# A change to a kernel

A Trainium2 kernel in raw Bass. Each change is traced through the code before it is run; then its result is given, and at the end why.

## The inputs

The reference program's inputs, by name, type and shape:

~~~text
x: float32 [16, 128, 128]
ctx_1024: float32 [16, 128, 128]
L0_xattn_Wq: float32 [16, 128, 64]
L0_xattn_Wk: float32 [16, 128, 64]
L0_xattn_Wv: float32 [16, 128, 64]
L0_xattn_Wo: float32 [1024, 128]
L0_ffn_w_gate: float32 [352, 128]
L0_ffn_w_up: float32 [352, 128]
L0_ffn_w_down: float32 [128, 352]
L1_xattn_Wq: float32 [128, 1024]
L1_xattn_Wk: float32 [128, 1024]
L1_xattn_Wv: float32 [128, 1024]
L1_xattn_Wk_ip: float32 [128, 1024]
L1_xattn_Wv_ip: float32 [128, 1024]
L1_xattn_Wo: float32 [1024, 128]
L1_xattn_bo: float32 [128]
L1_ffn_rw1: float32 [128, 512]
L1_ffn_rb1: float32 [512]
L1_ffn_rw2: float32 [512, 8]
L1_ffn_rb2: float32 [8]
L1_ffn_w1: float32 [8, 128, 512]
L1_ffn_b1: float32 [8, 512]
L1_ffn_w2: float32 [8, 512, 128]
L1_ffn_b2: float32 [8, 128]
~~~

## The kernel

This version passes the check below. Parts that the changes do not touch are left out, as marked.

~~~python
import math
from contextlib import ExitStack
import concourse.bass as bass
from concourse import mybir
ALU = mybir.AluOpType
ACT = mybir.ActivationFunctionType
AX_X = mybir.AxisListType.X
F32 = mybir.dt.float32
F32R = mybir.dt.float32r
I32 = mybir.dt.int32
U32 = mybir.dt.uint32
P = 128
B, S, D = 16, 128, 128
H, HD = 16, 64
INNER = H * HD
PAIR = 2
GROUPS = B // PAIR
HB = 4
BLOCKS = H // HB
STEPS = BLOCKS * 2
TILES = HB * HD // P
TEXT = 77
FF = 352
FT = [(0, 128), (128, 128), (256, FF - 256)]
QB = 16
# ... lines 26 to 38 left out
def build_program(nc, x, ctx_in, L0_Wq, L0_Wk, L0_Wv, L0_Wo, w_gate, w_up, w_down,
# ... lines 40 to 42 left out
    def sem(name):
        return keep.enter_context(nc.semaphore(name))
    def sbuf(name, shape, dt=F32, mem=None):
        return (mem or keep).enter_context(nc.sbuf_tensor(name, shape, dt))
    def psum_banks(names, mem):
        return [mem.enter_context(nc.psum_tensor(n, [P, 512], F32)) for n in names]
    with keep:
# ... lines 50 to 65 left out
        mem = ExitStack()
# ... lines 67 to 69 left out
        causal = sbuf("causal", [P, S], F32, mem)
# ... lines 71 to 76 left out
        mem = ExitStack()
# ... lines 78 to 88 left out
        mem = ExitStack()
# ... lines 90 to 99 left out
        dnT = sbuf("dnT", [P, len(FT), D], F32, mem)
        over = ExitStack()
        fw_raw = sbuf("fw_raw", [P, 2, len(FT), P], F32, over)
        dw_raw = sbuf("dw_raw", [P, FF], F32, over)
        over.close()
        silu_h = sbuf("silu_h", [P, PAIR, FF], F32, mem)
        hqT = sbuf("hqT", [P, PAIR, len(FT), S], F32, mem)
        mem.close()
        w2_sb = sbuf("w2_sb", [P, E, KT_HID, D], F32)
        ffn_rest = sbuf("ffn_rest", [P, FFN_REST])
        gatesT = big_raw[0:E, 0:B * S].rearrange("e (b s) -> e b s", b=B)
        gates_dram = nc.dram_tensor("gates_scratch", (E, B, S), F32, kind="Internal").ap()
        mem = ExitStack()
        rstd = sbuf("rstd", [P, B], F32, mem)
        stats = sbuf("stats", [P, B, 6], F32, mem)
        mean_var = sbuf("mean_var", [P, B, 2], F32, mem)
        w_raw = [sbuf(f"w_raw{i}", [P, INNER], F32, mem) for i in range(3)]
        ctx_sb = sbuf("ctx_sb", [P, B, D], F32, mem)
        xn_sb = [sbuf(f"xn_sb{i}", [P, QUAD, D], F32, mem) for i in range(2)]
        mem.close()
        mem = ExitStack()
        QT = [sbuf(f"QT{i}", [P, TILES, PAIR, S], F32, mem) for i in range(2)]
        KT = [sbuf(f"KT{i}", [P, TILES, PAIR, S], F32, mem) for i in range(2)]
        V = [sbuf(f"V{i}", [P, PAIR, HB * HD], F32, mem) for i in range(2)]
        scores = [sbuf(f"scores{i}", [P, HB, S], F32, mem) for i in range(4)]
        probs = [sbuf(f"probs{i}", [P, HB, S], F32, mem) for i in range(2)]
        probsT = [sbuf(f"probsT{i}", [P, HB, S], F32, mem) for i in range(4)]
        headsT = sbuf("headsT", [P, PAIR, TILES, S], F32, mem)
        st_hi = [sbuf(f"st_hi{i}", [P, PAIR, S], F32R, mem) for i in range(2)]
        st_lo = [sbuf(f"st_lo{i}", [P, PAIR, S], F32R, mem) for i in range(2)]
        neg_max = sbuf("neg_max", [P, 4, 2, HB], F32, mem)
        sums = sbuf("sums", [P, 4, 2, HB], F32, mem)
        rsums = sbuf("rsums", [P, 4, 2, HB], F32, mem)
        mem.close()
        mem = ExitStack()
        hid_hi = [sbuf(f"hid_hi{i}", [P, QUAD, S], F32R, mem) for i in range(KT_HID)]
        hid_lo = [sbuf(f"hid_lo{i}", [P, QUAD, S], F32R, mem) for i in range(KT_HID)]
        gate_bc = sbuf("gate_bc", [P, E, QUAD, S], F32, mem)
        gated = big_raw[:, B * S:B * S + QUAD * S]
        gatesT_q = big_raw[0:E, B * S + QUAD * S:B * S + 2 * QUAD * S]
        accT = sbuf("accT", [P, QUAD, S], F32, mem)
        logits = sbuf("logits", [P, B, E], F32, mem)
        top_val = sbuf("top_val", [P, B, E], F32, mem)
        top_idx = sbuf("top_idx", [P, B, E], U32, mem)
        idx_f = sbuf("idx_f", [P, B, TOPK], F32, mem)
        gate_p = sbuf("gate_p", [P, 4, B], F32, mem)
        pick = sbuf("pick", [P, TOPK, B, E], F32, mem)
        gates = sbuf("gates", [P, B, E], F32, mem)
        mem.close()
        mem = ExitStack()
# ... lines 150 to 156 stand in the diff
        mem.close()
        mem = ExitStack()
        pm_h = psum_banks(["pm_h0", "pm_h1"], mem)
        pm_y = psum_banks(["pm_y0", "pm_y1"], mem)
        pm_b, pm_l = psum_banks(["pm_b", "pm_l"], mem)
        pm_y += psum_banks(["pm_y2", "pm_y3"], mem)
        mem.close()
        s_x = [sem(f"x_loaded{q}") for q in range(QUADS)]
        s_ctx = [sem(f"ctx_loaded{q}") for q in range(QUADS)]
        s_w0 = [sem(f"w0_loaded{i}") for i in range(3)]
        s_big1 = sem("l1_raw_loaded")
        s_small = sem("small_loaded")
        s_wo0 = sem("l0_wo_loaded")
        s_const = sem("constants")
        s_split0_hi = sem("l0_hi_ready")
        s_split0_lo = sem("l0_lo_ready")
        s_ctxp = sem("ctx_transposed")
        s_ctx_hi = sem("ctx_hi_ready")
        s_ctx_lo = sem("ctx_lo_ready")
        s_split1 = sem("l1_split")
        s_fz = sem("ffn_pad_zeroed")
        s_fw = [sem(f"ffn_w_loaded{i}") for i in range(3)]
        s_bigm = sem("moe_raw_loaded")
        s_w2 = sem("w2_loaded")
        s_splitm = sem("moe_split")
        s_out = sem("out_stored")
        s_bc = [sem(f"gates_of_expert_loaded{e}") for e in range(E)]
        class Chain:
            def __init__(self, eng, name):
                self.eng, self.sem, self.n = eng, sem(name), 0
            def rebase(self, n):
                self.n = n
            def mark(self, ins):
                ins.then_inc(self.sem, 1)
                self.n = self.n + 1
            def need(self):
                self.eng.wait_ge(self.sem, self.n)
            def link(self, ins):
                ins.then_inc(self.sem, 1)
                self.n = self.n + 1
                self.eng.wait_ge(self.sem, self.n)
        def wait_pos(eng, s, n):
            if not isinstance(n, int) or n > 0:
                eng.wait_ge(s, n)
        SS = {k: sem(k) for k in
              ("scores_ready", "masked", "shifted", "exp_ready", "sums_ready", "probs_ready", "pT_ready",
               "pT_copied", "heads_ready", "heads_copied", "out_ready", "x_updated", "q_ready", "k_ready",
               "v_ready", "q_copied", "k_copied", "v_copied", "ctx_staged", "max_ready", "sum_ready",
               "w_quant", "wT_ready", "w_hi", "w_lo", "centerA", "msA", "rstdA", "xq", "tA", "hiA", "loA", "gate",
               "tanh", "gate_read", "up", "h", "hq", "hT", "hT_copied", "down", "x_ffn", "centerC", "msC", "rstdC", "xnC",
               "tC", "hiC", "loC", "centerD", "msD", "rstdD", "xnD", "tD", "hiD", "loD")}
        NG = 2 * GROUPS
        SEGS = [[(0, S)], [(0, TEXT), (TEXT, S)]]
        def l1w(name):
            cols = slice(L1_W[name], L1_W[name] + INNER)
# ... lines 212 to 247 left out
        def trunk_tensor(pe):
            def project_q(m, g, hb, lay):
                wait_pos(pe, SS["k_copied"], m)
                bank = ps_proj[(3 * hb + 1) % 2]
                for t in range(TILES):
                    cols = slice((hb * TILES + t) * P, (hb * TILES + t + 1) * P)
                    ins = three_pass(pe, bank[:, t * 256:(t + 1) * 256], WQ[lay], cols,
                                     xnT_hi[:, bass.ds(g * PAIR, PAIR), :], xnT_lo[:, bass.ds(g * PAIR, PAIR), :])
                ins.then_inc(SS["q_ready"], 1)
            def project_k(m, g, hb, lay):
                wait_pos(pe, SS["v_copied"], m - 1)
                bank = ps_proj[(3 * hb) % 2]
                for t in range(TILES):
                    cols = slice((hb * TILES + t) * P, (hb * TILES + t + 1) * P)
                    for (k0, k1), w in zip(SEGS[lay], WK[lay]):
                        ins = three_pass(pe, bank[:, t * 256 + k0 * PAIR:t * 256 + k1 * PAIR], w, cols,
                                         ctxT_hi[:, bass.ds(g, 1), k0:k1, :], ctxT_lo[:, bass.ds(g, 1), k0:k1, :])
                ins.then_inc(SS["k_ready"], 1)
            def project_v(m, G, hb, lay, last):
                if hb == 0:
                    pe.wait_ge(SS["ctx_staged"], G + 1)
                pe.wait_ge(SS["q_copied"], m + 1 + (not last))
                bank = ps_proj[(3 * hb) % 2]
                cols = slice(hb * HB * HD, (hb + 1) * HB * HD)
                for bb in range(PAIR):
                    dst = bank[:, bb * 256:(bb + 1) * 256]
                    n = 0
                    for i, (w_hi, w_lo) in enumerate(WV[lay]):
                        for st, w in ((st_lo, w_hi), (st_hi, w_lo), (st_hi, w_hi)):
                            ins = nc.tensor.matmul(dst, st[i][:, bb, :], w[:, cols], start=(n == 0),
                                                   stop=(n == 3 * len(SEGS[lay]) - 1))
                            n += 1
                ins.then_inc(SS["v_ready"], 1)
            def slot(s, n, a, c, d):
                if s == 2 and c is not None:
# ... lines 283 to 285 left out
                    for b in range(PAIR):
                        for t, (r0, rn) in enumerate(FT):
# ... lines 288 to 292 left out
                    if isinstance(a, int) and a == 0:
                        pe.wait_ge(SS["w_lo"], 2)
                        pe.wait_ge(SS["w_hi"], 3)
                    wait_pos(pe, SS["h"], a)
                    wait_pos(pe, SS["loD"], a - 3)
                    for b in range(PAIR):
                        ins = nc.tensor.transpose(pf[0][:, b * S:(b + 1) * S], fx[:, b, :], ident[:, :])
                    ins.then_inc(SS["tA"], 1)
                if s == 3 and c is not None:
                    pe.wait_ge(SS["hT_copied"], PAIR * (c + 1))
                    for b in range(PAIR):
                        for t, (r0, rn) in enumerate(FT):
                            ins = nc.tensor.matmul(pf[1][:, b * D:(b + 1) * D], hqT[0:rn, b, t, :], dnT[0:rn, t, :],
                                                   start=(t == 0), stop=(t == len(FT) - 1))
                    ins.then_inc(SS["down"], 1)
                if s in (4, 6) and a is not None:
                    i = s // 2 - 2
                    if i == 0:
                        pe.wait_ge(SS["loA"], a + 1)
                        wait_pos(pe, SS["x_ffn"], a)
                    else:
                        pe.wait_ge(SS["gate_read"], a + 1)
                        wait_pos(pe, SS["loC"], a)
                    for b in range(PAIR):
                        dst = pf[b][:, 0:FF]
                        nc.tensor.matmul(dst, fqT_lo[:, b, :], guT_hi[:, i, :], start=True, stop=False)
                        nc.tensor.matmul(dst, fqT_hi[:, b, :], guT_lo[:, i, :], start=False, stop=False)
                        ins = nc.tensor.matmul(dst, fqT_hi[:, b, :], guT_hi[:, i, :], start=False, stop=True)
                    ins.then_inc(SS["gate"] if i == 0 else SS["up"], 1)
                if s == 5 and c is not None:
                    pe.wait_ge(SS["xnC"], c + 1)
                    if a is not None:
                        pe.wait_ge(SS["gate_read"], a + 1)
                    for b in range(PAIR):
                        ins = nc.tensor.transpose(pf[1][:, b * S:(b + 1) * S], fy[:, b, :], ident[:, :])
                    ins.then_inc(SS["tC"], 1)
                if s == 7 and d is not None:
                    pe.wait_ge(SS["xnD"], d + 1)
                    if a is not None:
                        pe.wait_ge(SS["h"], a + 1)
                    wait_pos(pe, SS["loD"], d)
                    for b in range(PAIR):
                        ins = nc.tensor.transpose(pf[0][:, b * S:(b + 1) * S], fz[:, b, :], ident[:, :])
                    ins.then_inc(SS["tD"], 1)
            def step(G, g, s, lay, prev, first=False, last=False, nxt=None, f=None):
                n = G * STEPS + s
                nxt = lay if nxt is None else nxt
                if s < STEPS:
                    hb, par = s // 2, s % 2
                    m = G * BLOCKS + hb
                    if par == 0:
                        pe.wait_ge(SS["q_copied"], m + 1)
                        pe.wait_ge(SS["k_copied"], m + 1)
                    l2 = prev if s < 2 else lay
                    if l2 == 0:
# ... lines 348 to 359 stand in the diff
                if s < STEPS:
                    if par == 1:
                        project_v(m, G, hb, lay, last and hb == BLOCKS - 1)
                    elif hb + 1 < BLOCKS:
                        project_q(m + 1, g, hb + 1, lay)
                        project_k(m + 1, g, hb + 1, lay)
                    elif not last:
                        if nxt != lay:
                            pe.wait_ge(s_split1, 2 * GROUPS)
                        if nxt == 1:
                            pe.wait_ge(SS["loC"], 1 if nxt != lay else g + 2)
                        project_q(m + 1, 0 if nxt != lay else g + 1, 0, nxt)
                        project_k(m + 1, 0 if nxt != lay else g + 1, 0, nxt)
                if first:
                    weights_transpose(pe, s)
                if s % STEPS in (0, 3, 5, 6, 7):
                    slot(s % STEPS, **f)
                if (s >= 2 or not first) and s - 2 < STEPS:
                    pe.wait_ge(SS["probs_ready"], n - 1)
                    wait_pos(pe, SS["pT_copied"], n - 2)
                    for j in range(HB):
                        ins = nc.tensor.transpose(ps_pT[:, j * S:(j + 1) * S], probs[s % 2][:, j, :], ident[:, :])
                    ins.then_inc(SS["pT_ready"], 1)
                if s % STEPS == 2:
                    slot(s % STEPS, **f)
                if s % 2 == 0 and (s >= 4 or not first) and s < STEPS + 4:
                    mr = G * BLOCKS + (s - 4) // 2
                    hr = ((s - 4) // 2) % BLOCKS
                    pe.wait_ge(SS["pT_copied"], n - 2)
                    pe.wait_ge(SS["v_copied"], mr + 1)
                    wait_pos(pe, SS["x_updated"], mr)
                    for bb in range(PAIR):
                        for t in range(TILES):
                            for par in range(2):
                                i = t * 2 + par
# ... lines 395 to 401 stand in the diff
                    hr = ((s - 5) // 2) % BLOCKS
                    lr = prev if s < 5 else lay
                    pe.wait_ge(SS["heads_copied"], mr + 1)
                    if first and s == 5:
                        pe.wait_ge(s_wo0, 16)
                    if isinstance(G, int) and G == GROUPS and s == 5:
                        pe.wait_ge(s_small, 16 * 8)
                    with_bias = hr == 0 and lr == 1
                    if with_bias:
                        nc.tensor.matmul(ps_heads[:, 0:PAIR * D], ones_row[:, :], bo2[:, :, :],
                                         start=True, stop=False, skip_group_check=True)
                    for bb in range(PAIR):
                        for t in range(TILES):
                            ins = nc.tensor.matmul(ps_heads[:, bb * D:(bb + 1) * D], headsT[:, bb, t, :],
                                                   Wo[lr][:, hr * TILES + t, :],
                                                   start=(t == 0 and not with_bias),
                                                   stop=(t == TILES - 1), skip_group_check=True)
                    ins.then_inc(SS["out_ready"], 1)
                if last and s == 1:
                    bias_transpose(pe)
                if STEPS <= s < STEPS + KT_HID:
                    router_tile(pe, 0, s - STEPS)
            project_q(0, 0, 0, 0)
            project_k(0, 0, 0, 0)
            pe.wait_ge(NS["lo"], QUADS)
            pe.wait_ge(s_ctx_lo, QUADS)
            pe.wait_ge(s_split0_lo, 3)
            trunk(pe, step)
            return slot
        def trunk_scalar(act):
            def copy_q(m, hb):
                act.wait_ge(SS["q_ready"], m + 1)
                nc.scalar.activation(QT[hb % 2][:, :, :, :].rearrange("p t b s -> p (t b s)"),
                                     ps_proj[(3 * hb + 1) % 2][:, :], ACT.Copy,
                                     scale=float(HD) ** -0.5).then_inc(SS["q_copied"], 1)
            def copy_k(m, hb):
                act.wait_ge(SS["k_ready"], m + 1)
                nc.scalar.activation(KT[hb % 2][:, :, :, :],
                                     ps_proj[(3 * hb) % 2][:, :].rearrange("p (t s b) -> p t b s", t=TILES, b=PAIR),
                                     ACT.Copy).then_inc(SS["k_copied"], 1)
            def mean_square(g, which, src, name):
                act.wait_ge(SS["center" + name], g + 1)
                wait_pos(act, SS["rstd" + name], 2 * g - 1)
                for b in range(PAIR):
                    ins = nc.scalar.activation(fsq[:, b, :], src[:, b, :], ACT.Square, scale=float(D) ** -0.5,
                                               accum_out=fms[:, which, b:b + 1])
                ins.then_inc(SS["ms" + name], 1)
            def high(g, bank, name):
                act.wait_ge(SS["t" + name], g + 1)
                nc.scalar.activation(xnT_hi[:, bass.ds(g * PAIR, PAIR), :],
# ... lines 452 to 485 left out
            def step(G, g, s, lay, prev, first=False, last=False, nxt=None, f=None):
                n = G * STEPS + s
                if s < STEPS:
                    hb, par = s // 2, s % 2
                    m = G * BLOCKS + hb
                    if par == 0 and (hb + 1 < BLOCKS or not last):
                        copy_q(m + 1, (hb + 1) % BLOCKS)
                early_slot(s % STEPS, **f)
                if s < STEPS:
                    if par == 0 and (hb + 1 < BLOCKS or not last):
                        copy_k(m + 1, (hb + 1) % BLOCKS)
                    if par == 1:
                        act.wait_ge(SS["v_ready"], m + 1)
                        wait_pos(act, SS["heads_ready"], m - 1)
                        nc.scalar.activation(V[hb % 2][:, :, :].rearrange("p b d -> p (b d)"),
                                             ps_proj[(3 * hb) % 2][:, :], ACT.Copy).then_inc(SS["v_copied"], 1)
                    if lay == 0:
                        act.wait_ge(SS["max_ready"], n + 1)
                        for j in range(HB):
                            ins = nc.scalar.activation(scores[s % 4][:, j, :], scores[s % 4][:, j, :], ACT.Exp,
                                                       bias=neg_max[:, s % 4, 0, j:j + 1])
                    else:
                        act.wait_ge(SS["shifted"], g * STEPS + s + 1)
                        ins = nc.scalar.activation(scores[s % 4][:, :, :], scores[s % 4][:, :, :], ACT.Exp)
                    ins.then_inc(SS["exp_ready"], 1)
                if first:
                    weights_high(act, s)
                slot(s % STEPS, **f)
                if (s >= 2 or not first) and s - 2 < STEPS:
                    act.wait_ge(SS["pT_ready"], n - 1)
                    wait_pos(act, SS["heads_ready"], G * BLOCKS + (s - 6) // 2 + 1)
                    nc.scalar.activation(probsT[(s - 2) % 4][:, :, :].rearrange("p h s -> p (h s)"),
                                         ps_pT[:, :], ACT.Copy).then_inc(SS["pT_copied"], 1)
                if s % 2 == 0 and (s >= 4 or not first) and s < STEPS + 4:
                    mr = G * BLOCKS + (s - 4) // 2
                    act.wait_ge(SS["heads_ready"], mr + 1)
                    wait_pos(act, SS["out_ready"], mr)
                    nc.scalar.activation(headsT[:, :, :, :].rearrange("p b t s -> p (b t s)"),
                                         ps_heads[:, :], ACT.Copy).then_inc(SS["heads_copied"], 1)
                if last and s == 1:
                    bias_copy(act)
                if s == STEPS - 1 and last:
                    nc.scalar.preload_act_table(ACT.Silu)
                if STEPS <= s < STEPS + KT_HID:
                    router_silu(act, 0, s - STEPS)
            nc.scalar.preload_act_table(ACT.Exp)
            copy_q(0, 0)
            copy_k(0, 0)
            trunk(act, step)
            early_slot(6, None, None, None, GROUPS - 1)
            return slot
        def trunk_vector(dve):
            chain, count = Chain(dve, "t_chain"), {}
            def update_x(mr, g):
                dve.wait_ge(SS["out_ready"], mr + 1)
                wait_pos(dve, SS["x_updated"], mr)
                xs = x_sb[:, bass.ds(g * PAIR, PAIR), :]
# ... lines 543 to 549 stand in the diff
                return v.rearrange("p (n a) -> p n a", a=1).broadcast_to([P, v.shape[-1], QB])
            def blocks(t, n):
                return t[:, 0:n].rearrange("p (n q) -> p n q", q=QB)
            def q_max(qs, src, n):
                chain.mark(nc.vector.tensor_reduce(qs[:, 2, 0:n // QB], src, AX_X, ALU.max,
                                                   apply_absolute_value=True))
            def q_inverse(qs, n):
                sc, inv, amax = (qs[:, i, 0:n // QB] for i in range(3))
                chain.need()
                chain.mark(nc.vector.tensor_scalar(sc, amax, 1.0 / 6.0, 1e-12, ALU.mult, ALU.max))
                chain.need()
                chain.mark(nc.vector.tensor_scalar(amax, sc, 1.0 + 2.0 ** -23, None, ALU.mult))
                chain.need()
                chain.mark(nc.vector.reciprocal(inv, amax))
            def q_divide(qs, dst, src):
                chain.need()
                chain.mark(nc.vector.tensor_tensor(dst, src, bc_q(qs[:, 1, 0:src.shape[1]]), ALU.mult))
            def q_exponent(xn, n):
                chain.need()
                chain.mark(nc.vector.tensor_scalar(q_c[:, 0:n].bitcast(I32), xn[:, 0:n].bitcast(I32), EXPONENT,
                                                   None, ALU.bitwise_and))
            def q_magic(n):
                chain.need()
                chain.mark(nc.vector.tensor_scalar(q_c[:, 0:n], q_c[:, 0:n], 1.0, MAGIC, ALU.max, ALU.mult))
            def q_round(xn, n):
                chain.need()
                chain.mark(nc.vector.tensor_tensor(xn[:, 0:n], xn[:, 0:n], q_c[:, 0:n], ALU.add))
            def q_back(xn, n):
                chain.need()
                chain.mark(nc.vector.tensor_tensor(xn[:, 0:n], xn[:, 0:n], q_c[:, 0:n], ALU.subtract))
            def q_scaled(qs, dst, src):
                chain.need()
                return nc.vector.tensor_tensor(dst, src, bc_q(qs[:, 0, 0:src.shape[1]]), ALU.mult)
            def quantise_weights(part):
                i, stage = divmod(part, 7)
                if stage == 0:
                    dve.wait_ge(s_fw[i], 16 * (1 if i == 2 else 2))
                if stage == 2 and i > 0:
                    dve.wait_ge(SS["w_quant"], i)
                n = FF if i == 2 else len(FT) * P
                src = dw_raw[:, :] if i == 2 else fw_raw[:, i, :, :].rearrange("p t n -> p (t n)")
                v, qs = src.rearrange("p (n q) -> p n q", q=QB), q_scale[i % 2]
                if stage == 0:
                    q_max(qs, v, n)
                if stage == 1:
                    q_inverse(qs, n)
                if stage == 2:
                    q_divide(qs, v, v)
                if stage == 3:
                    q_exponent(src, n)
                    q_magic(n)
                if stage == 4:
                    q_round(src, n)
                if stage == 5:
                    q_back(src, n)
                if stage == 6:
                    q_scaled(qs, v, v).then_inc(SS["w_quant"], 1)
            def row_sums(which, xs):
                chain.mark(nc.vector.tensor_reduce(fmean[:, which, :], xs, AX_X, ALU.add))
            def center(which, dst, xs, name):
                chain.need()
                nc.vector.scalar_tensor_tensor(out=dst[:, :, :], in0=bc_d(fmean[:, which, :]), scalar=-1.0 / D,
                                               in1=xs, op0=ALU.mult, op1=ALU.add).then_inc(SS["center" + name], 1)
# ... lines 613 to 627 left out
            def slot(s, part, n, a, c, d):
# ... lines 629 to 665 left out
                        q_scaled(q_scale[1], hv, blocks(q_xn, NH)).then_inc(SS["hq"], 1)
                if a is not None and at == (0, 3):
                    dve.wait_ge(SS["hiA"], a + 1)
                    nc.vector.tensor_tensor(fqT_lo[:, :, :],
                                            pf[0][:, 0:PAIR * S].rearrange("p (b s) -> p b s", b=PAIR),
                                            fqT_hi[:, :, :].bitcast(F32), ALU.subtract).then_inc(SS["loA"], 1)
                if c is not None:
                    if at == (3, 2):
                        dve.wait_ge(SS["down"], c + 1)
                        nc.vector.tensor_tensor(x_of(c), pf[1][:, 0:PAIR * D].rearrange("p (b d) -> p b d", b=PAIR),
                                                x_of(c), ALU.add).then_inc(SS["x_ffn"], 1)
                    if at == (3, 3):
                        dve.wait_ge(SS["x_ffn"], c + 1)
                    if at == (4, 0):
                        row_sums(1, x_of(c))
                        center(1, fy, x_of(c), "C")
                    if at == (4, 3):
                        scale_rows(c, 1, fy, "C").then_inc(SS["xnC"], 1)
                    if at == (5, 3):
                        low(c, pf[1], "C")
                if d is not None:
                    if at == (4, 3):
                        dve.wait_ge(SS["x_updated"], (GROUPS + d + 1) * BLOCKS)
                    if at == (5, 1):
                        row_sums(2, x_of(d))
                    if at == (5, 2):
                        center(2, fz, x_of(d), "D")
                    if at == (6, 2):
                        scale_rows(d, 2, fz, "D").then_inc(SS["xnD"], 1)
                    if at == (7, 3):
                        low(d, pf[0], "D")
                if a is not None:
                    if at == (4, 3):
                        dve.wait_ge(SS["tanh"], a + 1)
                        for b in range(PAIR):
                            ins = nc.vector.scalar_tensor_tensor(out=silu_h[:, b, :], in0=silu_h[:, b, :], scalar=1.0,
                                                                 in1=pf[b][:, 0:FF], op0=ALU.add, op1=ALU.mult)
                        ins.then_inc(SS["gate_read"], 1)
                    if at == (6, 3):
                        dve.wait_ge(SS["up"], a + 1)
                        dve.wait_ge(SS["gate_read"], a + 1)
                        for b in range(PAIR):
                            ins = nc.vector.scalar_tensor_tensor(out=silu_h[:, b, :], in0=silu_h[:, b, :], scalar=0.5,
                                                                 in1=pf[b][:, 0:FF], op0=ALU.mult, op1=ALU.mult)
                        ins.then_inc(SS["h"], 1)
                    if at == (6, 3):
                        dve.wait_ge(SS["h"], a + 1)
                    if at == (7, 0):
                        q_max(q_scale[1], hv, NH)
                    if at == (7, 1):
                        q_inverse(q_scale[1], NH)
                    if at == (7, 2):
                        q_divide(q_scale[1], blocks(q_xn, NH), hv)
            def step(G, g, s, lay, prev, first=False, last=False, nxt=None, f=None):
                n = G * STEPS + s
                def part(i):
                    if first and i > 0 and 2 + 3 * s + i < 21:
                        quantise_weights(2 + 3 * s + i)
                    if first and i == 0:
                        weights_low(dve, s)
                    slot(s % STEPS, i, **f)
                if s == 0:
                    if isinstance(G, int) and G == GROUPS + 1:
                        count["before"] = chain.n
                    if not isinstance(G, int) and lay == 1:
                        count["first"], count["round"] = chain.n, chain.n - count["before"]
                        chain.rebase((g - 2) * count["round"] + count["first"])
                    if isinstance(G, int) and G == NG - 3:
                        chain.rebase(count["first"] + (GROUPS - 5) * count["round"])
                if s % 2 == 0 and (s >= 6 or not first) and s < STEPS + 5:
                    if s >= 6:
                        update_x(G * BLOCKS + (s - 6) // 2, g)
                    else:
                        update_x(G * BLOCKS + (s - 6) // 2, GROUPS - 1 if prev != lay else g - 1)
# ... lines 740 to 756 stand in the diff
                if (s >= 1 or not first) and s - 1 < STEPS:
                    dve.wait_ge(SS["exp_ready"], n)
                    for i, (k0, k1) in enumerate(SEGS[before]):
                        ins = nc.vector.tensor_reduce(sums[:, p4, i, :], scores[p4][:, :, k0:k1], AX_X, ALU.add)
                    ins.then_inc(SS["sum_ready"], 1)
                part(1)
# ... lines 763 to 769 stand in the diff
                    dve.wait_ge(SS["sum_ready"], n)
                    nc.vector.reciprocal(rsums[:, p4, 0:len(SEGS[before]), :],
                                         sums[:, p4, 0:len(SEGS[before]), :]).then_inc(SS["sums_ready"], 1)
                part(2)
                part(3)
            setup_vector(dve, quantise_weights)
            trunk(dve, step)
            for s in (5, 6):
                for i in range(4):
                    slot(s, i, None, None, None, GROUPS - 1)
            return slot
        def trunk_gpsimd(pool):
            def stage(G, g, lay):
                for i, (k0, k1) in enumerate(SEGS[lay]):
                    for st, src in ((st_hi, ctxT_hi), (st_lo, ctxT_lo)):
                        ins = nc.gpsimd.tensor_copy(st[i][:, :, k0:k1],
                                                    src[:, bass.ds(g, 1), k0:k1, :].rearrange("p g s b -> p (g b) s"))
                ins.then_inc(SS["ctx_staged"], 1)
            def rstd_of(g, which, name):
                pool.wait_ge(SS["ms" + name], g + 1)
                nc.gpsimd.tensor_tensor(frstd[:, which, :], fms[:, which, :], eps_sb[:, :],
                                        ALU.add).then_inc(SS["rstd" + name], 1)
                pool.wait_ge(SS["rstd" + name], 2 * g + 1)
                nc.gpsimd.tensor_tensor(frstd[:, which, :], frstd[:, which, :], minus_half[:, 0:PAIR],
                                        ALU.pow).then_inc(SS["rstd" + name], 1)
            def slot(s, n, a, c, d):
                if s == 2 and n is not None:
                    rstd_of(n, 0, "A")
                if s == 4 and c is not None:
                    rstd_of(c, 1, "C")
                if s == 6 and d is not None:
                    rstd_of(d, 2, "D")
            def step(G, g, s, lay, prev, first=False, last=False, nxt=None, f=None):
                n = G * STEPS + s
                nxt = lay if nxt is None else nxt
                slot(s % STEPS, **f)
                if (s >= 1 or not first) and s - 1 < STEPS:
                    r = (s - 1) % 4
                    pool.wait_ge(SS["sums_ready"], n)
                    wait_pos(pool, SS["pT_ready"], n - 2)
                    for i, (k0, k1) in enumerate(SEGS[prev if s == 0 else lay]):
                        ins = nc.gpsimd.tensor_tensor(probs[(s - 1) % 2][:, :, k0:k1], scores[r][:, :, k0:k1],
                                                      rsums[:, r, i, :].rearrange("p (h a) -> p h a", a=1)
                                                      .broadcast_to([P, HB, k1 - k0]), ALU.mult)
                    ins.then_inc(SS["probs_ready"], 1)
                if lay == 0:
                    hi, lo, loaded, n_loads, split, per = l1_hi, l1_lo, s_big1, 5, s_split1, L1_COLS // GROUPS
                else:
                    hi, lo, loaded, n_loads, split, per = moe_hi, moe_lo, s_bigm, 2, s_splitm, MOE_COLS // GROUPS
                s_copy, s_low = ((1, 3), (5, 6))[lay]
                if s == s_copy:
                    if isinstance(g, int) and g == 0:
                        pool.wait_ge(loaded, 16 * n_loads)
                        if lay == 1:
# ... lines 824 to 831 left out
                if s == STEPS - 1 and not last:
                    pool.wait_ge(SS["v_ready"], (G + 1) * BLOCKS)
                    if nxt != lay:
# ... lines 835 to 837 left out
                    stage(G + 1, 0 if nxt != lay else g + 1, nxt)
# ... lines 839 to 845 left out
        RH = slice(0, HID)
        def expert_cols(e, k):
            return slice(HID + e * HID + k * P, HID + e * HID + (k + 1) * P)
# ... lines 849 to 857 left out
        def router_tile(pe, q, k):
            if isinstance(q, int) and q == 0:
                pe.wait_ge(s_splitm, 2 * GROUPS)
                pe.wait_ge(SS["shifted"], GROUPS * STEPS)
            wait_pos(pe, MS["r_silu"], q * KT_HID + k - 1)
            three_pass(pe, pm_h[k % 2][:, :], (moe_hi, moe_lo), slice(k * P, (k + 1) * P),
# ... lines 864 to 989 left out
        def moe_vector(dve, slot):
            for q in range(QUADS):
                dve.wait_ge(MS["lg"], (q + 1) * KT_HID)
                lq = logits[:, bass.ds(q * QUAD, QUAD), :]
                nc.vector.tensor_tensor(lq, pm_l[:, 0:QUAD * E].rearrange("p (b e) -> p b e", b=QUAD),
                                        rb2_bc[:, :].rearrange("p (a e) -> p a e", a=1).broadcast_to([P, QUAD, E]),
                                        ALU.add).then_inc(MS["lg_copied"], 1)
# ... lines 997 to 1013 left out
            def gate_values():
                dve.wait_ge(MS["exp"], 1)
                chain.link(nc.vector.tensor_scalar(gate_p[:, 0, :], gate_p[:, 1, :], 1.0, None, ALU.add))
# ... lines 1017 to 1019 left out
                def over_e(v):
                    return v.rearrange("p (b a) -> p b a", a=1).broadcast_to([P, B, E])
                for c in range(TOPK):
                    chain.link(nc.vector.tensor_tensor(
                        pick[:, c, :, :], over_e(idx_f[:, :, c]),
                        iota_e[:, :].rearrange("p (a e) -> p a e", a=1).broadcast_to([P, B, E]), ALU.is_equal))
                    chain.link(nc.vector.tensor_tensor(pick[:, c, :, :], pick[:, c, :, :], over_e(gate_p[:, 2 + c, :]),
                                                       ALU.mult))
                nc.vector.tensor_tensor(gates[:, :, :], pick[:, 0, :, :], pick[:, 1, :, :],
                                        ALU.add).then_inc(MS["gates"], 1)
# ... lines 1030 to 1051 left out
            def add(q, e):
                dve.wait_ge(MS["y_gated"], q * E + e + 1)
                acc = accT[:, :, :].rearrange("p b s -> p (b s)")
                nc.vector.tensor_tensor(acc, acc, gated[:, :], ALU.add).then_inc(MS["y_summed"], 1)
# ... lines 1056 to 1059 left out
            def finish(q):
                dve.wait_ge(MS["out_ready"], q + 1)
                xq = x_sb[:, bass.ds(q * QUAD, QUAD), :]
                nc.vector.tensor_tensor(xq, pm_l[:, :].rearrange("p (b d) -> p b d", b=QUAD), xq,
                                        ALU.add).then_inc(MS["x_final"], 1)
# ... lines 1065 to 1067 left out
            def terms(q, i, first):
                for e in range(E):
                    at = FIRST[e] if first and e in FIRST else (e + 1) * KT_HID - 1 + GATE_LAG
                    if e > 0 and i == at + 1:
                        add(q, e)
# ... lines 1073 to 1105 left out
        def quad(q):
            return slice(q * QUAD, (q + 1) * QUAD)
# ... lines 1108 to 1119 left out
        def weights_transpose(pe, s):
            if s in (2, 4):
                i = s // 2 - 1
                pe.wait_ge(SS["w_quant"], i + 1)
                for t, (r0, rn) in enumerate(FT):
                    ins = nc.tensor.transpose(pf[i][:, r0:r0 + rn], fw_raw[0:rn, i, t, :], ident[0:rn, 0:rn])
                ins.then_inc(SS["wT_ready"], 1)
            if s == 7:
                pe.wait_ge(SS["w_quant"], 3)
                pe.wait_ge(SS["w_lo"], 1)
                for t, (r0, rn) in enumerate(FT):
                    ins = nc.tensor.transpose(pf[0][0:rn, t * P:(t + 1) * P], dw_raw[:, r0:r0 + rn], ident[:, :])
                ins.then_inc(SS["wT_ready"], 1)
        def weights_high(act, s):
# ... lines 1134 to 1137 left out
            if s == 7:
                act.wait_ge(SS["wT_ready"], 3)
                for t, (r0, rn) in enumerate(FT):
# ... lines 1141 to 1163 left out
        def setup_vector(dve, quantise_weights):
            def statistics(q):
# ... lines 1166 to 1174 left out
                nc.vector.tensor_scalar(rstd[:, quad(q)], mean_var[:, quad(q), 1], EPS, None,
                                        ALU.add).then_inc(NS["stats"], 1)
# ... lines 1177 to 1200 left out
            for q, parts in enumerate(((0,), (1,), (2,), ())):
# ... lines 1202 to 1206 left out
        def load_gates(sp, q, e):
            sp.dma_start(gate_bc[:, e:e + 1, :, :],
                         gates_dram[e:e + 1, bass.ds(q * QUAD, QUAD), :].rearrange("(a e) b s -> a e b s", a=1)
                         .broadcast_to([P, 1, QUAD, S])).then_inc(s_bc[e], 16)
# ... lines 1211 to 1214 left out
        block = keep.enter_context(nc.Block())
        @block.sync
        def _(sp):
# ... lines 1218 to 1220 left out
            for i, w in enumerate((w_gate, w_up)):
# ... lines 1222 to 1230 left out
            for i, w in enumerate((L0_Wq, L0_Wk, L0_Wv)):
# ... lines 1232 to 1239 left out
            for bb in range(PAIR):
                sp.dma_start(bo2[:, bb, :], L1_bo.rearrange("(a n) -> a n", a=1)).then_inc(s_small, 16)
            sp.dma_start(rw2_sb[:, :, :], rw2.rearrange("(k p) e -> p k e", p=P)).then_inc(s_small, 16)
            sp.dma_start(rb2_bc[:, :], rb2.rearrange("(a e) -> a e", a=1).broadcast_to([P, E])).then_inc(s_small, 16)
# ... lines 1244 to 1266 left out
        def _(pool):
            nc.gpsimd.memset(ident[:, :], 0.0).then_inc(s_const, 1)
            nc.gpsimd.memset(fw_raw[:, :, 2, :], 0.0).then_inc(s_fz, 1)
            nc.gpsimd.memset(causal[:, :], 0.0)
# ... lines 1271 to 1280 left out
            nc.gpsimd.affine_select(out=causal[:, :], in_=causal[:, :], compare_op=ALU.is_ge, fill=NEG,
# ... lines 1282 to 1327 left out
~~~

## The check

Each version is built for the chip and then run in the instruction-level simulator with its race detector on. The run must end, and the outputs must be finite and agree with the reference within bounds. A version can fail by a data race, a semaphore race, a deadlock, NaN or inf, wrong values, a read of memory that it has not written, or a refusal by the build. The simulator fills memory that was never written with NaN and refuses most reads of bytes that still belong to an earlier tile.

## Change 1, to the kernel above

~~~diff
--- before.py
+++ after.py
@@ -150,7 +150,7 @@
         pn = psum_banks([f"pn{i}" for i in range(8)], mem)
         mem.close()
         mem = ExitStack()
-        ps_scores = psum_banks(["ps_s0", "ps_s1"], mem)
+        ps_scores = mem.enter_context(nc.psum_tensor("ps_s", [P, 2, 2, PAIR, S], F32))
         ps_proj = psum_banks(["ps_j0", "ps_j1"], mem)
         ps_pT, ps_heads = psum_banks(["ps_t", "ps_h"], mem)
         pf = psum_banks(["pf0", "pf1"], mem)
@@ -348,12 +348,11 @@
                         wait_pos(pe, SS["masked"], n - 1)
                     else:
                         wait_pos(pe, SS["shifted"], g * STEPS + s - 1)
-                    rows = slice(HD * par, HD * par + HD)
-                    for t in range(TILES):
-                        for bb in range(PAIR):
-                            j = t * PAIR + bb
-                            ins = nc.tensor.matmul(ps_scores[par][:, j * S:(j + 1) * S], QT[hb % 2][rows, t, bb, :],
-                                                   KT[hb % 2][rows, t, bb, :], start=True, stop=True)
+                    for bb in range(PAIR):
+                        for half in range(2):
+                            rows = slice(HD * half, HD * half + HD)
+                            ins = nc.tensor.matmul(ps_scores[:, half, par, bb, :], QT[hb % 2][rows, par, bb, :],
+                                                   KT[hb % 2][rows, par, bb, :], start=True, stop=True)
                     ins.then_inc(SS["scores_ready"], 1)
                 if s % STEPS in (1, 4):
                     slot(s % STEPS, **f)
@@ -395,7 +394,7 @@
                                 ins = nc.tensor.matmul(
                                     ps_heads[par * HD:(par + 1) * HD, (bb * TILES + t) * S:(bb * TILES + t + 1) * S],
                                     V[hr % 2][:, bb, i * HD:(i + 1) * HD],
-                                    probsT[(s - 4 + par) % 4][:, t * PAIR + bb, :], start=True, stop=True)
+                                    probsT[(s - 4 + t) % 4][:, par * PAIR + bb, :], start=True, stop=True)
                     ins.then_inc(SS["heads_ready"], 1)
                 if s % 2 == 1 and (s >= 5 or not first) and s < STEPS + 4:
                     mr = G * BLOCKS + (s - 5) // 2
@@ -543,7 +542,7 @@
                 nc.vector.tensor_tensor(xs, ps_heads[:, 0:PAIR * D].rearrange("p (b d) -> p b d", b=PAIR), xs,
                                         ALU.add).then_inc(SS["x_updated"], 1)
             def over_keys(v, width):
-                return v.rearrange("p (h a) -> p h a", a=1).broadcast_to([P, HB, width])
+                return v.rearrange("p (a b c) -> p a b c", a=2, c=1).broadcast_to([P, 2, PAIR, width])
             def bc_d(v):
                 return v.rearrange("p (b a) -> p b a", a=1).broadcast_to([P, PAIR, D])
             def bc_q(v):
@@ -740,17 +739,18 @@
                 if s < STEPS:
                     dve.wait_ge(SS["scores_ready"], n + 1)
                     wait_pos(dve, SS["probs_ready"], n - 3)
-                    sc = scores[s % 4]
-                    src = ps_scores[s % 2][:, :].rearrange("p (h s) -> p h s", h=HB)
+                    sc = scores[s % 4][:, :, :].rearrange("p (a b) s -> p a b s", a=2)
+                    src = ps_scores[:, :, s % 2, :, :]
                     if lay == 0:
-                        nc.vector.tensor_tensor(sc[:, :, :], src,
-                                                causal[:, :].rearrange("p (a s) -> p a s", a=1).broadcast_to([P, HB, S]),
-                                                ALU.add).then_inc(SS["masked"], 1)
+                        nc.vector.tensor_tensor(sc, src,
+                                                causal[:, :].rearrange("p (a b s) -> p a b s", a=1, b=1)
+                                                .broadcast_to([P, 2, PAIR, S]), ALU.add).then_inc(SS["masked"], 1)
                         dve.wait_ge(SS["masked"], n + 1)
-                        src = sc[:, :, :]
+                        src = sc
                     for i, (k0, k1) in enumerate(SEGS[lay]):
-                        ins = nc.vector.tensor_reduce(neg_max[:, s % 4, i, :], src[:, :, k0:k1], AX_X, ALU.max,
-                                                      negate=True)
+                        ins = nc.vector.tensor_reduce(
+                            neg_max[:, s % 4, i, :].rearrange("p (a b) -> p a b", a=2), src[:, :, :, k0:k1], AX_X,
+                            ALU.max, negate=True)
                     ins.then_inc(SS["max_ready"], 1)
                 part(0)
                 p4, before = (s - 1) % 4, prev if s == 0 else lay
@@ -763,7 +763,7 @@
                 if s < STEPS and lay == 1:
                     dve.wait_ge(SS["max_ready"], n + 1)
                     for i, (k0, k1) in enumerate(SEGS[lay]):
-                        ins = nc.vector.tensor_tensor(sc[:, :, k0:k1], src[:, :, k0:k1],
+                        ins = nc.vector.tensor_tensor(sc[:, :, :, k0:k1], src[:, :, :, k0:k1],
                                                       over_keys(neg_max[:, s % 4, i, :], k1 - k0), ALU.add)
                     ins.then_inc(SS["shifted"], 1)
                 if (s >= 1 or not first) and s - 1 < STEPS:
~~~

### Trace

1. The diff, hunk by hunk.
- Hunk 1: `ps_s0`, `ps_s1` (one bank each) become one PSUM tensor `ps_s` of shape `[P, 2, 2, PAIR, S]`, indexed (half, par, bb, s).
- Hunk 2: the score matmuls of a step now cover tile `par` with both row halves, writing `ps_scores[:, half, par, bb, :]`; the waits on `masked` and `shifted` are unchanged.
- Hunk 3: the heads matmul reads `probsT[(s - 4 + t) % 4][:, par * PAIR + bb, :]`.
- Hunk 4: `over_keys` returns a 4-D broadcast `[P, 2, PAIR, width]`.
- Hunk 5: VectorE reads `ps_scores[:, :, s % 2, :, :]`; `sc` and `causal` get 4-D views, `neg_max` a 3-D one.
- Hunk 6: the shift uses the 4-D `sc` and `src`.

2. Layout of `ps_s`. A partition holds 2·2·2·128 = 1024 fp32 = 4096 bytes, two banks, the same space as the two old tensors, so the count stays 2 + 2 + 2 + 2 = 8 banks. Strides in elements: half 512, par 256, bb 128. A bank is 512 fp32, so `half` now selects the bank and `par` selects columns 0:256 or 256:512 inside it. Before the change `par` selected the bank. Call the banks X (half 0) and Y (half 1). An even step writes X[0:256] and Y[0:256]; an odd step writes X[256:512] and Y[256:512]. All 128 partitions are written, since `QT[...][rows, par, bb, :]` has 128 columns.

3. Are the matmul operands legal? Each output is 128 fp32 inside one bank. `QT` and `KT` are `[P, TILES, PAIR, S]` with TILES = 4·64/128 = 2, so `par` in {0, 1} is a valid tile index. Both operands start at partition 0 (half 0) or 64 (half 1), K = 64. The two row tiles now go to different banks: order of issue is X (rows 0:64), Y (rows 64:128), X, Y. The Trainium skill, "PSUM — Partial Sum Buffer", forbids different row tiles in one bank at once; here each bank gets one row tile only, which closes that question. Every matmul has `start=True, stop=True`, so clearing the bank's written-bits loses no open accumulation, and data is not cleared.

4. Does the head numbering stay consistent? Step with parity `par` computes, at index a·2 + b of `scores`, tile `par`, half a, batch b, that is head `par * 2 + a` of the block. In the heads matmul at s = 4, `i = t * 2 + par` with the inner `par` now meaning the half. It needs the probabilities of tile t, produced by step s − 4 + t, at index half·PAIR + bb. The line reads `probsT[(s - 4 + t) % 4][:, par * PAIR + bb, :]`: for t = 1, par = 0, bb = 1 that is `probsT[1][:, 1, :]`, step 1 (tile 1), half 0, batch 1, head 2, and `V[...][:, bb, 128:192]` is head 2. The mapping agrees. The buffers read are still those of steps s − 4 and s − 3, both covered by `pe.wait_ge(SS["pT_copied"], n - 2)`: at n = 4 the value 2 means steps 0 and 1 are copied.

5. The 4-D views on VectorE. `src` is `[P, 2, PAIR, S]` with steps 512, 128, 1, all within the tensor's 1024-element row, so the partitions come from dim 0 alone. It is three free dims and one PSUM input per instruction. `neg_max[:, s % 4, i, :]` rearranged `(a b)` puts the maximum of (a, b) at index a·2 + b, which is the `j` that ScalarE uses in `bias=neg_max[:, s % 4, 0, j:j + 1]` against `scores[s % 4][:, j, :]`. `over_keys` splits the same four values into `[P, 2, 2, 1]` and broadcasts the last dim. `sums`, `rsums` and `probs` keep the flat index j. The values are right if the accesses are ordered.

6. Is the TensorE write of step n ordered against the VectorE read of step n − 1? The wait before the score matmuls is `wait_pos(pe, SS["masked"], n - 1)`. `masked` counts one per layer-0 step, so the value n − 1 means steps 0 to n − 2 have been read out. That fitted the old layout: step n reused the bank of step n − 2, and step n − 1 lay in the other bank. In the new layout step n − 1 lies in the same two banks as step n.

7. First trip, G = 0.
- s = 0, n = 0: TensorE writes X[0:256], Y[0:256] and increments `scores_ready` to 1. It then issues `project_q(1, ...)` and `project_k(1, ...)`. Their waits are `k_copied` ≥ 1 and `wait_pos(pe, SS["v_copied"], 0)`, which is skipped; neither involves VectorE's `masked`.
- VectorE, s = 0: `dve.wait_ge(SS["scores_ready"], 1)`, then the masking `tensor_tensor` reads X[0:256] and Y[0:256] on all partitions and increments `masked` to 1.
- s = 1, n = 1: par = 1, so the `q_copied` and `k_copied` waits are skipped, and `wait_pos(pe, SS["masked"], 0)` issues nothing. TensorE writes X[256:512], Y[256:512].
- Between the two TensorE steps only `weights_transpose(pe, 0)`, which does nothing for s = 0, and `slot(0, **f)` stand. Part of `slot` is left out, as are the values of `f`, so what it waits on at s = 0 is not visible.

8. A trip that does not pass through `slot` or a projection wait on VectorE: s = 1 to s = 2 in the first group. After the scores of n = 1, TensorE calls `slot(1)`, whose printed branches have no case for s = 1, then `project_v`, waiting on `ctx_staged` ≥ 1 (GpSimd) and `q_copied` ≥ 2 (ScalarE's `copy_q(1, 1)`, which follows only `q_ready`). At s = 2 it waits on `q_copied` ≥ 2, `k_copied` ≥ 2 and `masked` ≥ 1. `copy_k(1, 1)` is in ScalarE's step 0, ahead of any wait on `max_ready` 2. So only the read of step 0 is known complete, while VectorE's read of step 1 (X[256:512], Y[256:512], released by `scores_ready` 2) is free to run while step 2 writes X[0:256], Y[0:256].

9. Middle and last trips. At n = 10 the wait is `masked` ≥ 9, steps up to 8. Other waits before it: `probs_ready` ≥ 8 in step 9 implies steps up to 8 only. Step 9's read remains unordered. In layer 1 the wait is `shifted` ≥ g·8 + s − 1, again two steps back, and there VectorE reads PSUM four times per step (two reduces, two shifts), so the window is longer. At the last step, g = 7, s = 7, the wait is 62 while step 6's read produces 63.

10. Is this a fault though the bytes differ? The Trainium skill, "PSUM — Partial Sum Buffer", states that a TensorE write and a VectorE read on one bank and quadrant collide even at disjoint columns, and that the guard must go by bank and quadrant, not by address. Both accesses span all four quadrants of X and Y. The pair is an unordered PSUM bank conflict.

11. Weighing. Space, operand shapes and head numbering hold, and no semaphore count changed, so no deadlock or semaphore race arises. The missing order between the score matmuls of step n and VectorE's read of step n − 1 is there in every step, independent of schedule, first shown in full at n = 2 and probably present at n = 1. A refusal of the 5-D PSUM tensor by the build is possible but no printed line shows it. The forecast is a data race in the form of a bank conflict on `ps_s`.

Verdict before the run: it fails with a data race (chance of passing: 13 in 100).

### Result

The version failed with a data race.

~~~text
PsumBankConflict: PSUM bank conflict (core 0): DVE READ(ps_s) and the earlier PE WRITE(ps_s) both use PSUM bank 0, partitions 0-31, and nothing orders them: the earlier instruction is PE instruction #63 and engine DVE is only synchronized with PE instructions through #48.
Prior Instruction I-2866 :  PE Matmult out=[dt.float32@ps_s_set+384:[[1024, 128], [1, 128]]] in=[dt.float32@KT0_set+384:[[512, 64], [1, 128]], dt.float32@QT0_set+384:[[512, 64], [1, 128]]] start_tensor_calc=True stop_tensor_calc=True tile_size=(64, 128) tile_position=(0, 0) 
Current Instruction I-7286 : DVE TensorTensor wait:S[scores_ready]>=1 out=[dt.float32@scores0_set:[[512, 128], [1, 512]]] in=[dt.float32@ps_s_set:[[1024, 128], [512, 2], [1, 256]], dt.float32@causal_set:[[128, 128], [0, 2], [0, 2], [1, 128]]] op=AluOpType.add  update:S[masked]++1
~~~

## Trying a fix

Steps 6, 7 and 10 found it: `ps_s+384` in PE #63 is step 1's last half-0 score write; the DVE read behind `scores_ready>=1` is step 0's, bank 0. DVE is synchronized only through #48. The guard must require step n-1's read, in both layers.

~~~diff
--- before.py
+++ after.py
@@ -344,9 +344,9 @@
                         pe.wait_ge(SS["q_copied"], m + 1)
                         pe.wait_ge(SS["k_copied"], m + 1)
-                    l2 = prev if s < 2 else lay
+                    l2 = prev if s < 1 else lay
                     if l2 == 0:
-                        wait_pos(pe, SS["masked"], n - 1)
+                        wait_pos(pe, SS["masked"], n)
                     else:
-                        wait_pos(pe, SS["shifted"], g * STEPS + s - 1)
+                        wait_pos(pe, SS["shifted"], g * STEPS + s)
                     for bb in range(PAIR):
                         for half in range(2):
~~~

Each score write now follows the preceding step's last PSUM read. At the layer change, s = 0 waits for `masked` 64; s = 1 must wait for `shifted` 1, since `masked` 65 never comes, hence `s < 1`. The new risk is a deadlock through left-out slot waits, but printed VectorE work before each signal needs only TensorE steps already issued. Space and layout stay unchanged, so passing is likely. Chance of passing: 85 in 100.

The patched version passed the check.

The run confirms that the later `masked` and `shifted` waits with `s < 1` pass together; `s < 1` was not tested alone, nor was the patched version run on a chip. The patch cures the fault and keeps the new layout and both row halves. It gives up the overlap of step n's score writes with VectorE's PSUM read of step n − 1. The forecast's deadlock risk through left-out slot waits did not appear. No other printed place needs mending.

## Why change 1 failed

The rule is in the message and in the Trainium skill, "PSUM — Partial Sum Buffer", which agree: a TensorE write and a VectorE read on one bank and quadrant collide even at disjoint columns. That page reports an error status and wrong reads where the two accesses overlap in time, so a run on a chip could be harmed too (not run).

The same wait stood in the original kernel, where `ps_scores[par]` gave consecutive steps different banks.

The trace in hindsight. Steps 6 and 10 decided it: the wait lags two steps while step n − 1 now shares both banks, and disjoint columns do not help.

Step 7 described the reported pair but left it open because part of `slot` and the values of `f` are left out. The message settles that nothing there orders the two, so the conflict is at n = 1, which step 11 called only probable. Step 11 also says too much with "first shown in full at n = 2": the trip of step 8 calls `slot(1)`, and `early_slot` stands before `copy_k(1, 1)`, both of which are partly or wholly left out, so n = 2 is no more fully shown than n = 1. The result also settles step 11's doubt about the build: the 5-D PSUM tensor was accepted. The layer-1 conflict of step 9 is the same fault and was not reported by itself; the `shifted` wait of the patched version closes it.

To carry over. When a change moves the double-buffer index of a PSUM tensor from the bank to columns inside a bank, work out the bank of each write and read from the strides, and check that the TensorE wait covers the other engine's latest read of that bank in the same 32-partition quadrants, not only of the same columns.
